# A change to a kernel

A Trainium2 kernel in raw Bass. Each change is traced through the code before it is run; then its result is given, and at the end why.

## The inputs

From the reference program:

~~~python
kernel_name = 'mk_seq_preln_d2_jaxref_r8_5ddeb3'
~~~

The reference program's inputs, by name, type and shape:

~~~text
L0_attn_hidden_states: float32 [2, 1024, 128]
L0_attn_q_w: float32 [128, 128]
L0_attn_k_w: float32 [128, 128]
L0_attn_v_w: float32 [128, 128]
L0_attn_b_w: float32 [128, 4]
L0_attn_qc_w: float32 [128, 1, 4]
L0_attn_kc_w: float32 [128, 1, 4]
L0_attn_vc_w: float32 [128, 1, 4]
L0_attn_fir_w1: float32 [128, 1, 1]
L0_attn_fir_w3: float32 [128, 1, 3]
L0_attn_fir_w7: float32 [128, 1, 7]
L0_attn_fir_w31: float32 [128, 1, 31]
L0_attn_mlp_w1: float32 [224, 128]
L0_attn_mlp_b1: float32 [128]
L0_attn_mlp_w2: float32 [128, 24]
L0_attn_mlp_b2: float32 [24]
L0_attn_gate_log_temp: float32 [4]
L0_attn_onorm_w: float32 [32]
L0_attn_o_w: float32 [128, 128]
L0_ffn_router_w: float32 [8, 128]
L0_ffn_router_b: float32 [8]
L0_ffn_gate_w: float32 [8, 512, 128]
L0_ffn_up_w: float32 [8, 512, 128]
L0_ffn_down_w: float32 [8, 128, 512]
L1_attn_Wq: float32 [128, 128]
L1_attn_bq: float32 [128]
L1_attn_Wk: float32 [128, 128]
L1_attn_bk: float32 [128]
L1_attn_Wv: float32 [128, 128]
L1_attn_bv: float32 [128]
L1_attn_Wo: float32 [128, 128]
L1_attn_bo: float32 [128]
L1_ffn_Wr: float32 [8, 128]
L1_ffn_W1: float32 [8, 128, 512]
L1_ffn_b1: float32 [8, 512]
L1_ffn_Wo: float32 [512, 128]
L1_ffn_bo: float32 [128]
L1_ffn_gamma: float32 [128]
L1_ffn_beta: float32 [128]
~~~

## The kernel

This version passes the check below. Parts that the changes do not touch are left out, as marked.

~~~python
import numpy as np
import concourse.bass as bass
import concourse.mybir as mybir
from concourse.alu_op_type import AluOpType as ALU
F32 = mybir.dt.float32
BF16 = mybir.dt.bfloat16
F16 = mybir.dt.float16
I32 = mybir.dt.int32
ACT = mybir.ActivationFunctionType
X = mybir.AxisListType.X
P = 128
B, L, D = 2, 1024, 128
T = B * L
NT = T // P
NTB = L // P
BLK = 512
# ... lines 17 to 23 stand in the diff
    return (n + 1) // 2 if dtype in (BF16, F16) else n
class Arena:
    def __init__(self, nc, words):
        self.t, self.words, self.top = nc.alloc_sbuf_tensor("arena", [P, words], F32), words, 0
    def reset(self):
        self.top = 0
    def take(self, shape, dtype=F32):
        at = self.top
        self.top += words_of(shape, dtype)
        assert self.top <= self.words, (self.top, self.words)
        return self.cut(at, shape, dtype)
    def cut(self, at, shape, dtype=F32):
# ... lines 36 to 45 left out
    def on(self, instruction, by=1):
# ... lines 47 to 49 left out
class Core:
    def __init__(self, nc):
        self.nc, self.mem, self.named = nc, {}, {}
        self.pe, self.dve, self.act, self.pool, self.sp = nc.tensor, nc.vector, nc.scalar, nc.gpsimd, nc.sync
        self.own_dve, self.own_act, self.own_pool = (Count(nc, "own_" + n) for n in ("dve", "act", "pool"))
        self.loads = Count(nc, "loads")
        self.psum = nc.alloc_psum_tensor("psum", [P, 8, BLK], F32)
# ... lines 57 to 69 left out
    def keep(self, name, shape, dtype=F32):
        self.mem[name] = self.nc.alloc_sbuf_tensor(name, shape, dtype)
    def sb(self, name, shape, dtype=F32):
        self.mem[name] = self.arena.take(shape, dtype)
        return self.mem[name]
    def load(self, name, source, shape, dtype=F32):
# ... lines 76 to 92 left out
def norm_rows(c, x, n):
    mv, rs, xn = c.mem["mv"], c.mem["rs"], c.mem["xn"]
    for t in range(n * TPB, (n + 1) * TPB):
        c.dve.tensor_scalar(xn[:, t, :], x[:, t, :], mv[:, t, 0:1], rs[:, t:t + 1],
                            ALU.subtract, ALU.mult).then_inc(c.sem("n_row"), 1)
def norm_pe(c, banks, blocks=range(NB)):
    pe, ps, k, xn, ident = c.pe, c.psum, c.turn, c.mem["xn"], c.mem["ident"]
# ... lines 100 to 106 left out
def norm_act(c, banks, out_at, blocks=range(NB)):
    act, ps, k, rs = c.act, c.psum, c.turn, c.mem["rs"]
# ... lines 109 to 111 left out
    for b in blocks:
        act.wait_ge(c.sem("n_turned"), NB * k + b + 1)
        act.copy(out_at(b), ps[:, banks[b % len(banks)], :]).then_inc(c.sem("n_xnt"), 1)
# ... lines 115 to 128 left out
    pe, ps, S = c.pe, c.psum, c.sem
# ... lines 130 to 137 left out
def route_pe(c, name, top):
    pe, ps, s, S = c.pe, c.psum, c.mem, c.sem
# ... lines 140 to 147 left out
        mm = pe.matmul(counts[:, (t + 1) * NE:], s["ones"][:], chosen[:, t, :].unsqueeze(1).broadcast_to([P, NT - t, NE]),
                       start=False, stop=t == NT - 1, skip_group_check=True)
    mm.then_inc(S(name + "_counted"), 1)
    step = 2 * TPB
    for q in range(0, TC, step):
        pe.wait_ge(S(name + "_lane"), q // step + 1)
        pe.wait_ge(S(name + "_carry"), q // step + 1)
# ... lines 155 to 160 left out
def choose_dve(c, name, bias, top):
    s, dve, own, ps, S = c.mem, c.dve, c.own_dve, c.psum, c.sem
# ... lines 163 to 167 left out
    dve.tensor_copy(s["values"][:], s["number"][:]).then_inc(S(name + "_values"), 1)
# ... lines 169 to 188 left out
    else:
# ... lines 190 to 193 left out
        dve.tensor_tensor(l2[:], l2[:], l1[:], ALU.subtract).then_inc(S(name + "_gap"), 1)
def spots_dve(c, name, top, masks):
    s, dve, own, ps, S = c.mem, c.dve, c.own_dve, c.psum, c.sem
    n, TC = columns_of(top), top * NT
    lanes, tiles_at = ps[:, 4, 0:P], ps[:, 4, P:P + n]
    row, pick2, whole = (s[v] for v in ("row", "pick2", "whole"))
# ... lines 200 to 207 left out
    step = 2 * TPB
    groups = [slice(q, q + step) for q in range(0, TC, step)]
    for r in groups:
        dve.tensor_tensor(at_tile[:, r, :], tile_of[:, r].unsqueeze(2).broadcast_to([P, step, n]),
                          tiles_at.unsqueeze(1).broadcast_to([P, step, n]), ALU.is_equal).then_inc(S(name + "_tile"), 1)
    for r in groups:
        dve.tensor_tensor(at_lane[:, r, :], lane_of[:, r].unsqueeze(2).broadcast_to([P, step, P]),
                          lanes.unsqueeze(1).broadcast_to([P, step, P]), ALU.is_equal).then_inc(S(name + "_lane"), 1)
def counts_of(c):
    ps = c.psum
    return ps[:, 3, 0:NT * NE].rearrange("p (t e) -> p t e", e=NE), ps[:, 3, NT * NE:(NT + 1) * NE]
def route0_dve(c):
    name, s, dve, own, ps, S = "f0", c.mem, c.dve, c.own_dve, c.psum, c.sem
    n = width_of(2)
    choose_dve(c, name, s["f0_rb"], 2)
    more, tiles, begin, end, below = (s[v] for v in ("more", "tiles", "begin", "end", "below"))
    before, count = counts_of(c)
# ... lines 225 to 231 left out
    dve_step(c, dve.scalar_tensor_tensor(s["row"][:], begin[:].unsqueeze(1).broadcast_to([P, NT, NE]), float(P), before, ALU.mult, ALU.add))
    spots_dve(c, name, 2, (s["first"][:, 0:NT, :], s["second"][:]))
    after, owner, expert = s["after"], s["owner"], s["expert"]
# ... lines 235 to 240 left out
    dve.tensor_scalar(s["source"][:], s["signed"][:], T - 1, None, ALU.bitwise_and).then_inc(S(name + "_sourced"), 1)
# ... lines 242 to 249 left out
    name, s, dve, own, ps, S = "f1", c.mem, c.dve, c.own_dve, c.psum, c.sem
    choose_dve(c, name, None, 1)
    begin, below, begun, first_tile, rank = (s[v] for v in ("begin", "below", "more", "tiles", "rank"))
    before, count = counts_of(c)
# ... lines 254 to 257 left out
    dve_step(c, dve.tensor_tensor(s["row"][:], begin[:].unsqueeze(1).broadcast_to([P, NT, NE]), before, ALU.add))
# ... lines 259 to 264 left out
    after, owner, steps, tile, place = (s[v] for v in ("after", "owner", "steps", "tile", "place"))
# ... lines 266 to 277 left out
def route_pool(c, name, top):
    s, pool, S = c.mem, c.pool, c.sem
    n, step, values = columns_of(top), 2 * TPB, s["values"]
    pool.wait_ge(S(name + "_values"), 1)
    for q in range(0, top * NT, step):
        r = slice(q, q + step)
        pool.wait_ge(S(name + "_tile"), q // step + 1)
# ... lines 285 to 300 left out
        self.pair, self.slot, self.turn = self.t % 2, self.t % SLOTS, self.t // SLOTS
        self.there = 0 <= self.t < n
def experts0_pe(c):
    name, pe, ps, m, S = "f0", c.pe, c.psum, c.mem, c.sem
# ... lines 305 to 339 left out
def experts0_dve(c):
    name, dve, ps, m, S = "f0", c.dve, c.psum, c.mem, c.sem
# ... lines 342 to 346 left out
    for s in range(n + 2):
        x0, u, d = (Lag(s, lag, n) for lag in range(3))
        if x0.there:
# ... lines 350 to 352 left out
            dve.tensor_copy(m["e_w"][:, x0.pair, 0:F], merged(m["e_up"][:, bass.ds(e, 1), 0:F])).then_inc(picked, 1)
            dve.wait_ge(turned, x0.t + 1)
            dve.tensor_copy(xt[:, x0.pair, :], ps[:, 6, 0:P]).then_inc(copied, 1)
        if u.there:
            dve.wait_ge(again, u.t + 1)
            dve.wait_ge(acted, u.t + 1)
            dve.tensor_tensor(h[:, u.pair, :], sg[:, u.pair, :], ps[:, 2 + u.pair, :], ALU.mult).then_inc(hidden, 1)
        if d.there:
# ... lines 361 to 363 left out
            dve.tensor_copy(y[:, d.slot, :], ps[:, 5 + 2 * d.pair, 0:P]).then_inc(ready, 1)
def experts0_act(c):
    name, act, ps, m, S = "f0", c.act, c.psum, c.mem, c.sem
# ... lines 367 to 370 left out
    for s in range(n + 1):
        x0, u = Lag(s, 0, n), Lag(s, 1, n)
        if x0.there:
# ... lines 374 to 376 left out
            act.copy(m["e_w"][:, x0.pair, F:2 * F], merged(m["e_up"][:, bass.ds(e, 1), F:2 * F])).then_inc(picked2, 1)
        if u.there:
            act.wait_ge(up, u.t + 1)
            act.activation(sg[:, u.pair, :], ps[:, u.pair, :], ACT.Silu).then_inc(acted, 1)
def experts0_pool(c, src, dst):
    name, pool, m, S = "f0", c.pool, c.mem, c.sem
# ... lines 383 to 414 left out
    n, at = columns_of(top), TABLES_AT
# ... lines 416 to 426 left out
    for mem, shape in (("lower", [P, NE * NE]), ("lanes", [P, P]), ("order", [P, NE])):
# ... lines 428 to 435 left out
    for name, shape in (("lo", [P, NT, NE]), ("wide", [P, NT, 32]), ("eq", [P, NT, NE]), ("best", [P, NT]),
                        ("pick", [P, NT, NE]), ("l1", [P, NT]), ("l2", [P, NT]), ("g1", [P, NT]),
                        ("begin", [P, NE]), ("end", [P, NE]), ("below", [P, NE, NE]),
                        ("row", [P, NT, NE]), ("pick2", [P, top, NT, NE]),
                        ("e_h", [P, 2, F])):
        c.sb(name, shape)
    for name, shape in (("first", [P, NT + 1, NE]), ("second", [P, NT, NE]), ("sel", [P, NT + 1, NE]), ("ones", [P, P]),
                        ("earlier_b", [P, P])):
        c.sb(name, shape, BF16)
    for name, shape in (("at_lane", [P, top * NT, P]), ("at_tile", [P, top * NT, n]), ("carry", [P, top * NT, n]),
                        ("values", [P, top * NT])):
        c.sb(name, shape, F16)
    c.sb("more", [P, NE], I32)
    c.sb("tiles", [P, NE], I32)
# ... lines 450 to 459 left out
    for name, shape in (("e_w", [P, 2, 2 * F]), ("e_up", [P, NE, 2 * F]), ("after", [1, n, NE]), ("owner", [1, n]), ("e_x", [P, GATHERED, D]), ("e_xt", [P, 2, P]),
                        ("e_sg", [P, 2, F]), ("e_y", [P, SLOTS, D]), ("e_back", [P, 2, NT, D]), ("g", [P, 2, NT]),
                        ("shift", [P, n]), ("to_spare", [P, n]), ("e_down", [P, NE, F])):
# ... lines 463 to 469 left out
    at = slice(n * TPB, (n + 1) * TPB)
    c.sp.dma_start(c.rows_x.rearrange("(p t) d -> p t d", p=P)[:, at, :], c.mem["xn"][:, at, :]).then_inc(c.sem("f0_rows"), 16)
def rows1_sp(c, part, blocks):
    at = slice(blocks[0] * TPB, (blocks[-1] + 1) * TPB)
    to = c.pairs.rearrange("(t p) (k d) -> p t k d", p=P, d=D)[:, at, part, :]
    c.sp.dma_start(to, c.mem[("xn", "x")[part]][:, at, :]).then_inc(c.sem("f1_rows"), 16)
# ... lines 476 to 481 left out
    c.weights, c.rows = 32, 16 * NB
# ... lines 483 to 486 left out
    dve, own, S = c.dve, c.own_dve, c.sem
# ... lines 488 to 496 left out
        at = slice(n * TPB, (n + 1) * TPB)
# ... lines 498 to 544 left out
    for name, shape in (("e_w", [P, W_SLOTS, F + FC]), ("rank", [P, NE]), ("after", [P, PASSES, NE]), ("owner", [P, PASSES]), ("tile", [P, PASSES]),
                        ("place", [P, PASSES]), ("mask", [P, PASSES]), ("e_x", [P, NT, 2 * D]), ("e_xt", [P, NT, P]),
                        ("e_down", [P, 1, F]), ("f1_v", [P, NT]), ("f1_r", [P, NT]), ("f1_e", [P, NT]), ("f1_half", [P, 1])):
# ... lines 548 to 557 left out
    m, dve, own, ps, S = c.mem, c.dve, c.own_dve, c.psum, c.sem
# ... lines 559 to 571 left out
    tiles = {0: tile_of_pass(c, dve, 0)}
# ... lines 573 to 590 left out
        at = slice(*GROUPS[g])
# ... lines 592 to 594 left out
        at = slice(*GROUPS[g])
# ... lines 596 to 629 left out
def ffn1_act(c):
    m, act, ps, S = c.mem, c.act, c.psum, c.sem
    w, h, rs = m["e_w"], m["e_h"], m["rs"]
    act.wait_ge(S("n_turned"), NB * (c.turn + 1))
    act.copy(xnt_block(c)(3), ps[:, 6, :]).then_inc(S("n_xnt"), 1)
# ... lines 635 to 637 left out
    def pick(p):
# ... lines 639 to 641 left out
        act.copy(w[:, p % W_SLOTS, :], merged(m["e_up"][:, bass.ds(experts[p], 1), :])).then_inc(S("f1_picked"), 1)
# ... lines 643 to 660 left out
        at = slice(*GROUPS[g])
# ... lines 662 to 665 left out
    pool, m, S = c.pool, c.mem, c.sem
    xs = m["e_x"]
    at = slice(3 * TPB, NT)
# ... lines 669 to 685 left out
        at = slice(*GROUPS[g])
# ... lines 687 to 697 left out
    pe, ps, m, S = c.pe, c.psum, c.mem, c.sem
# ... lines 699 to 702 left out
        mm = pe.transpose(ps[:, 6, j * P:(j + 1) * P], m["xn"][:, 3 * TPB + j, :], m["ident"][:])
# ... lines 704 to 714 left out
    tiles = {0: tile_of_pass(c, pe, 0)}
# ... lines 716 to 760 left out
NH, HD = 16, 8
NG = 4
HG = NH // NG
PAIRS = 7
KR = PAIRS * HD
KA = KR + 3
S1B = 64
QH = L // BLK
# ... lines 769 to 790 stand in the diff
def bank_of(i):
    return i % 3 if i < FIVE else ((5, 6) + tuple((FIVE + k) % 3 for k in range(3)))[(i - FIVE) % 5]
def before_in_bank(i):
    return max((k for k in range(max(0, i - 5), i) if bank_of(k) == bank_of(i)), default=None)
def attn1_memory(c, w):
    c.sb("a1_part", [P, 4, 3, BLK], BF16)
    c.sb("a1_v", [P, NT, D])
    c.sb("a1_q", [P, NG, QH, HG, BLK], BF16)
    c.sb("a1_p", [P, 3 * HG, BLK])
# ... lines 800 to 813 stand in the diff
    pool_step(c, pool.memset(c.mem["a1_k"][32:64].rearrange("p g h t -> p (g h t)").bitcast(F32), two))
    pool_step(c, pool.memset(c.mem["a1_va"][:], 0.0))
# ... lines 816 to 825 stand in the diff
        at += words_of(shape, F32)
        c.ahead.on(c.sp.dma_start(c.mem["a1_" + name][:], source.partition_broadcast(P) if whole else source), 16)
    assert at <= TABLES_AT
def tile_at(n):
    return n // 32, n % 32 // 16, n % 16 // 4, n % 4
def tiles_before(u):
    return [n for n in (2 * u + AHEAD, 2 * u + AHEAD + 1) if n < TILES]
def attn1_pe(c):
    pe, ps, m, S = c.pe, c.psum, c.mem, c.sem
    xnT, q, kk, va, pt, o = m["xnT"], m["a1_q"], m["a1_k"], m["a1_va"], m["a1_p"], m["a1_o"]
# ... lines 836 to 855 left out
    def max_half(n, half):
        g, qh, h, qt = tile_at(n)
        k, bank = g % NG, 3 + 2 * (n % 2)
        if half == 0:
# ... lines 860 to 868 left out
            if n >= 2:
                pe.wait_ge(S("a1_red"), n - 1)
        rows = slice(S1B, S1B + KR)
        mm = pe.matmul(ps[:, bank + half, :], q[rows, k, qh, h, qt * P:(qt + 1) * P],
                       kk[rows, k, h, half * BLK:(half + 1) * BLK], start=True, stop=True)
        if half == 1:
            mm.then_inc(S("a1_s1"), 1)
    def free_bank(i):
        if before_in_bank(i) is not None:
            pe.wait_ge(S("a1_exp"), before_in_bank(i) + 1)
        elif i >= FIVE:
            pe.wait_ge(S("a1_red"), TILES)
    def turn_rows(e):
        i = TAKEN["rows", e]
        pe.wait_ge(S("a1_split"), e + 1)
        if e == 0:
# ... lines 885 to 923 stand in the diff
    project(2)
    norm_pe(c, NORM_BANKS, (2, 3))
    project_v(0)
    project_v(1)
    project(3)
    project_v(2)
    project_v(3)
    for n in LATER:
        project(n)
# ... lines 933 to 939 stand in the diff
        for i, n in enumerate(beside or (None, None)):
            for half in range(2):
# ... lines 942 to 955 stand in the diff
        for j in range(TPB):
            mm = pe.transpose(ps[:, TURNED[b], j * P:(j + 1) * P], c.mem["xn"][:, b * TPB + j, :], m["ident"][:])
        mm.then_inc(S("n_turned"), 1)
def attn1_dve(c, x):
    dve, own, ps, m, S = c.dve, c.own_dve, c.psum, c.mem, c.sem
    mx, part = m["a1_mx"], m["a1_part"]
# ... lines 962 to 976 left out
    def subtract(n, third):
        t, p2 = m["a1_t"][:, n], part[:, n]
        dve.wait_ge(S(("a1_h0", "a1_h1")[third - 1]), n + 1)
        if third == 1:
            dve.tensor_tensor(t[:, 1, :], t[:, 0, :], p2[:, 0, :], ALU.subtract).then_inc(S("a1_r1d"), 1)
        else:
# ... lines 983 to 991 stand in the diff
    project(0)
    project(1)
    project(2)
    subtract(1, 1)
    subtract(2, 1)
    subtract(1, 2)
    subtract(2, 2)
# ... lines 999 to 1001 left out
    o, rd, halves, rows = m["a1_o"], m["a1_rd"], G * QH, m["xn"][:].rearrange("p t d -> p (t d)")
    def turn_pair(k):
# ... lines 1004 to 1006 left out
        sums = rd[:].rearrange("p k t -> p (k t)")
        dve.wait_ge(S("a1_o"), 2 * k + 2)
# ... lines 1009 to 1015 left out
    def turn(n):
# ... lines 1017 to 1020 left out
        if n < halves - 1:
            dve.wait_ge(S("a1_o"), n + 1)
            dve_step(c, dve.transpose(m["a1_ob"][:, k, :], o[:, n, :]))
        else:
            dve.wait_ge(S("a1_pv"), G * U)
            dve_step(c, dve.transpose(m["a1_ob"][:, k, :], ps[:, 7, :]))
        dve_step(c, dve.reciprocal(rd[:, k, :], ob[:, :, HD]))
        own.on(dve.tensor_tensor(oc[:, :, g * HD:(g + 1) * HD], ob[:, :, 0:HD],
                                 rd[:, k, :].unsqueeze(2).broadcast_to([P, BLK // 32, HD]), ALU.mult))
    def turn_back(b):
        dve.wait_ge(own.sem, own.n)
        dve.transpose(m["xnT"][:, b * BLK:(b + 1) * BLK], rows[:, b * BLK:(b + 1) * BLK]).then_inc(S("a1_back"), 1)
    def add_out(b):
        dve.wait_ge(S("a1_out"), b + 1)
        xb = x[:, b * TPB:(b + 1) * TPB, :]
        dve.tensor_tensor(xb, xb, ps[:, 3 + b % 2, :].rearrange("p (t d) -> p t d", d=D), ALU.add).then_inc(S("a1_added"), 1)
        dve.wait_ge(S("a1_added"), b + 1)
        norm_stats(c, x, b)
    dve.wait_ge(S("a1_biased"), 1)
    for k in range(NG):
        turn_pair(k)
    turn_back(0)
    turn_back(1)
    turn_pair(NG)
    turn_pair(NG + 1)
    add_out(0)
    turn_pair(NG + 2)
# ... lines 1048 to 1060 left out
def attn1_act(c, x):
    act, ps, m, S = c.act, c.psum, c.mem, c.sem
    pt, o = m["a1_p"], m["a1_o"]
    norm_act(c, NORM_BANKS, xnt_block(c), (0, 1))
    act.wait_ge(c.ahead.sem, c.ahead.n)
    def leading(n):
        if n >= 4:
            act.wait_ge(S(f"a1_st{n - 4}"), 48)
            if n - 4 < FIRST:
                act.wait_ge(S(f"a1_sf{n - 4}"), 48)
        act.wait_ge(S("a1_r0"), n + 1)
        act.copy(m["a1_part"][:, n % 4, 0, :], m["a1_t"][:, n % 4, 0, :]).then_inc(S("a1_h0"), 1)
    def following(n):
        if n in DVE_UNITS:
            act.wait_ge(S("a1_r1d"), n)
        else:
            act.wait_ge(S("a1_r1"), 1 if n == 0 else n - 1)
        act.copy(m["a1_part"][:, n % 4, 1, :], m["a1_t"][:, n % 4, 1, :]).then_inc(S("a1_h1"), 1)
# ... lines 1079 to 1085 left out
        for k, bank in enumerate(BANKS[n]):
# ... lines 1087 to 1089 left out
    def project_v(b):
        act.wait_ge(S("a1_vp"), b + 1)
        act.copy(m["a1_v"][:, b * TPB:(b + 1) * TPB, :], ps[:, 3 + b, :].rearrange("p (t d) -> p t d", d=D)).then_inc(S("a1_v"), 1)
# ... lines 1093 to 1097 left out
    following(1)
    following(2)
    project_v(0)
    project_v(1)
    leading(3)
    project_v(2)
    project_v(3)
    biased(6)
    biased(5)
# ... lines 1107 to 1122 stand in the diff
            act.wait_ge(S("a1_s2"), i + 1)
# ... lines 1124 to 1136 stand in the diff
        if u > 1 and u % NTB == 1:
            act.wait_ge(S("a1_pv"), u - 1)
            act.copy(o[:, u // NTB - 1, :], ps[:, 7, :]).then_inc(S("a1_o"), 1)
    table_ahead(c)
    rs, most, last = c.mem["rs"], slice(0, 3 * TPB), slice(3 * TPB, NT)
# ... lines 1142 to 1149 left out
    act.copy(xnt_block(c)(0), ps[:, TURNED[0], :]).then_inc(S("n_xnt"), 1)
    act.wait_ge(S("n_var"), c.turn + 2)
    act.activation(rs[:, last], rs[:, last], ACT.Sqrt).then_inc(S("n_root"), 1)
    for b in (1, 2):
        act.wait_ge(S("n_turned"), NB * (c.turn + 1) + b + 1)
        act.copy(xnt_block(c)(b), ps[:, TURNED[b], :]).then_inc(S("n_xnt"), 1)
def pool_step(c, instruction):
    c.own_pool.on(instruction)
    c.pool.wait_ge(c.own_pool.sem, c.own_pool.n)
def attn1_pool(c, x):
# ... lines 1160 to 1170 stand in the diff
        pool.wait_ge(S("a1_r2"), k + 1)
    def rotate(n):
        what, b = UNITS1[n]
        lpos, t = (b * BLK) % L, m["a1_t"][:, n % 4]
        pool.wait_ge(S(f"a1_b{n}"), 1)
# ... lines 1176 to 1179 left out
    def values(st):
        k, b = st % NG, st // NG
        if st >= NG:
            pool.wait_ge(S("a1_pv"), (st - NG + 1) * U)
        at = slice(k * HG * HD, (k + 1) * HG * HD)
        pool.tensor_tensor(va[:, :, k * HG:(k + 1) * HG, 0:HD],
                           v[:, b * NTB:(b + 1) * NTB, at].rearrange("p t (h d) -> p t h d", d=HD),
                           m["a1_bv"][:, at].rearrange("p (h d) -> p h d", d=HD).unsqueeze(1).broadcast_to([P, NTB, HG, HD]),
# ... lines 1188 to 1196 stand in the diff
        pool_step(c, pool.tensor_copy(msp[:, 0, :], mn[:, 0]))
        pool_step(c, pool.tensor_tensor(mn[:, 1], mn[:, 0], msp[:, 0, :], ALU.subtract))
# ... lines 1199 to 1226 stand in the diff
        at = slice(b * TPB, (b + 1) * TPB)
        pool.tensor_tensor(x[:, at, :], x[:, at, :], m["late"][:].unsqueeze(1).broadcast_to([P, TPB, D]), ALU.add).then_inc(S("f1_beta"), 1)
def attn1_sp(c):
    nc, sp, m, S = c.nc, c.sp, c.mem, c.sem
    q, kk, mt = m["a1_q"], m["a1_k"], m["a1_mt"]
    scr = [nc.dram_tensor(f"scr_{n}", [NH, HD, PAIRS, T], BF16, kind="Internal").ap() for n in "qk"]
    def store(n, third, heads, sem):
# ... lines 1234 to 1240 left out
        at = slice(heads[0] * HD, heads[1] * HD)
        to = scr[what].rearrange("h d r t -> (h d) r t")[at, :, b * BLK:(b + 1) * BLK]
        rows = to[:, 3 * third:min(3 * third + 3, PAIRS), :] if what == 0 else to[:, third:PAIRS:3, :]
        part = m["a1_part"][at, n % 4, third, :].unsqueeze(1).broadcast_to([rows.shape[0], rows.shape[1], BLK])
        sp.dma_start(rows, part).then_inc(S(f"{sem}{n}"), 16)
    def store_all(n):
        for third in range(3):
            store(n, third, (0, NH), "a1_st")
    def load(what, base, k, at, to, sem):
        sp.dma_start(to, scr[what][k * HG:(k + 1) * HG, :, :, at].rearrange("h d r t -> (d r) h t")).then_inc(S(sem), 16)
    def load_q(base, k, b, qh, name):
        at = slice(b * L + qh * BLK, b * L + (qh + 1) * BLK)
        load(0, base, k, at, q[base:base + KR, k, qh], name)
    def group(base, g, name):
        k, b = g % NG, g // NG
        load(1, base, k, slice(b * L, (b + 1) * L), kk[base:base + KR, k], name)
# ... lines 1257 to 1265 stand in the diff
        for third in range(3):
            store(n, third, first, "a1_sf")
            if n == 0 and third < 2:
                store(n, third, others, "a1_st")
    for n in range(FIRST):
# ... lines 1271 to 1274 left out
        else:
            load(1, S1B, 0, block[b], kk[S1B:S1B + KR, 0, :, block[b]], "a1_first")
# ... lines 1277 to 1279 left out
            store(n, third, others, "a1_st")
    store_all(3)
    sp.wait_ge(S("a1_st3"), 48)
    load_q(S1B, 0, 0, 1, "a1_second")
# ... lines 1284 to 1315 stand in the diff
    attn1_act(c, x)
    attn1_dve(c, x)
    attn1_pool(c, x)
    tables_sp(c, w, "f1", 1)
    c.mem["e_up"] = c.arena.cut(UP_AT, [P, NE, F + FC])
    c.sp.wait_ge(c.sem("a1_va"), G)
# ... lines 1322 to 1326 left out
    rows1_sp(c, 1, range(3))
def attn1_layout(a, out):
    swap = np.arange(D).reshape(-1, 2)[:, ::-1].reshape(-1)
    for n in ("q", "k"):
# ... lines 1331 to 1337 stand in the diff
    f = np.float32
    inv = (f(1.0) / f(10000.0) ** (np.arange(0, HD, 2, dtype=f) / f(HD))).astype(f)
    ang = np.repeat(np.arange(L, dtype=f)[:, None] * inv[None, :], 2, axis=1).T
    sign = np.where(np.arange(HD) % 2 == 0, f(-1), f(1))[:, None]
    out["a1_cos"] = np.tile(np.cos(ang), (NH, 1)).astype(f)
    out["a1_sin"] = np.tile(np.sin(ang) * sign, (NH, 1)).astype(f)
H0, DK = 4, 32
CH = 32
NCH = L // CH
# ... lines 1347 to 1351 left out
W_, SUO = (0, 5), ((1, 2), (3, 4))
ORD = (0, 2, 1, 3)
# ... lines 1354 to 1375 left out
def attn0_memory(c, w, x_in):
    sp, x, S = c.sp, c.mem["x"], c.sem
    def first(name, source, shape):
        sp.dma_start(c.sb(name, shape)[:], source).then_inc(S("a0_l_" + name), 16)
    def rows(n):
        sp.dma_start(x[:, n * TPB:(n + 1) * TPB, :], block_of(x_in, n)).then_inc(S(f"x{n}"), 16)
# ... lines 1382 to 1392 left out
    for n, shape in (("diag", [P, CH]), ("fw", [P, 44]), ("sel", [P, S6, 32]), ("share", [P, P]), ("strict", [P, CH]), ("incl", [P, CH]),
                     ("fw1", [P, 1]), ("w1s", [P, D]), ("w1x", [D, D]), ("w2", [D, 24]), ("b1", [D, 1]), ("ow", [D, D]),
                     ("onorm", [D, 1]), ("heads", [P, P])):
# ... lines 1396 to 1463 left out
def attn0_sp(c):
# ... lines 1465 to 1467 left out
    for b in range(B):
        sp.wait_ge(S("a0_conv_out"), 2 * b + 2)
        for j in range(4):
            for g in range(H0):
                sp.dma_start(v4[32 * j:32 * j + 32, g, b, PAD + j:PAD + L],
                             br[32 * g:32 * g + 32, 5, b * L:b * L + L - j]).then_inc(S(f"a0_v4{b}"), 16)
# ... lines 1474 to 1476 left out
def attn0_pool(c):
# ... lines 1478 to 1504 left out
    pool.tensor_tensor(parts[:, 2, :], rest, parts[:, 1, :], ALU.subtract).then_inc(S("a0_tables"), 1)
    pool.wait_ge(S("a0_tables"), 1)
    for j in (0, 1):
        n = ORD[j]
        pool.wait_ge(S("a0_hc"), j + 1)
        pool.tensor_tensor(stt[:, n, :], stt[:, n, :], m["part"][:, n, :], ALU.add).then_inc(S("a0_hfull"), 1)
# ... lines 1511 to 1517 left out
    for j in (0, 1):
        t, to = tmp[:, j], fu[:, block_sl(ORD[j])]
# ... lines 1520 to 1534 left out
def attn0_dve(c, x):
    dve, own, ps, m, S = c.dve, c.own_dve, c.psum, c.mem, c.sem
    bt, tt, op, br, raw, am, xnd, asub = (m[n] for n in ("bt", "tt", "op", "br", "raw", "am", "xnd", "asub"))
    z2, csum, sbuf, st, uh, mv, rs = (m[n] for n in ("z2", "csum", "sbuf", "st", "uh", "mv", "rs"))
# ... lines 1539 to 1551 left out
    def rows(n):
        at = slice(n * TPB, (n + 1) * TPB)
        if n == NB - 1:
            dve.wait_ge(S("n_root"), 1)
        else:
            dve.wait_ge(S("a0_root"), n + 1)
        dve_step(c, dve.reciprocal(rs[:, at], rs[:, at]))
        norm_rows(c, x, n)
# ... lines 1560 to 1592 left out
    for b in range(B):
        dve.transpose(op[:, :, b, VBTOK, :], xnd[:, b * L:(b + 1) * L].rearrange("p (n i) -> p n i", i=CH)).then_inc(S("a0_tok"), 1)
# ... lines 1595 to 1658 left out
    def product(terms_of, out_of):
        terms, made, sums = terms_of(0), own.n, []
        for k in range(8):
            if k < 7:
                if k >= 2:
                    dve.wait_ge(own.sem, sums[k - 2])
                following, later = terms_of(k + 1), own.n
# ... lines 1666 to 1680 left out
    for n in range(NCH):
        bank = SUO[n % 2]
        for b in range(B):
            dve.wait_ge(S("a0_u"), n * B + b + 1)
            dve.transpose(uh[:, b, :], ps[:, bank[b], BU]).then_inc(S("a0_uh"), 1)
        for b in range(B):
            dve.wait_ge(S("a0_s"), n * B + b + 1)
            if n < NCH - 1:
                dve.transpose(st[:, b, :], ps[:, bank[b], BS]).then_inc(S("a0_sc"), 1)
        for b in range(B):
            dve.tensor_copy(delta[:, b, n, :], ps[:, bank[b], BO]).then_inc(S("a0_oc"), 1)
# ... lines 1692 to 1700 left out
    stt, sqb, fu, part, tmp, lo, mh = (m[n] for n in ("stt", "sqb", "fu", "part", "tmp", "a0_lo", "a0_m"))
    def logits(e):
# ... lines 1703 to 1706 left out
        mx = mh[:, 32 * e:32 * e + 32]
# ... lines 1708 to 1713 left out
        dve.tensor_tensor(lo6, lo6, mx.unsqueeze(2).broadcast_to([P, 32, S6]), ALU.subtract).then_inc(S("a0_lm"), 1)
    def weights(e):
        lo6 = lo[:, 8 * e:8 * e + 8, :].rearrange("p t (h s) -> p (t h) s", h=H0)
        mx = mh[:, 32 * e:32 * e + 32]
# ... lines 1718 to 1726 left out
        dve.tensor_tensor(parts[:, :, 2, :], rest, parts[:, :, 1, :], ALU.subtract).then_inc(S("a0_wts"), 1)
    logits(0)
    dve.wait_ge(S("a0_oc"), B * NCH)
    for j in (2, 3):
        n = ORD[j]
        dve.wait_ge(S("a0_stat"), 20 + j + 1)
        dve.tensor_tensor(stt[:, n, :], ps[:, SUMS[n], :], part[:, n, :], ALU.add).then_inc(S("a0_full"), 1)
# ... lines 1734 to 1745 left out
    def add_out(j):
        n = ORD[j]
        dve.wait_ge(S("a0_out"), j + 1)
        xb = x[:, n * TPB:(n + 1) * TPB, :]
        dve_step(c, dve.tensor_tensor(xb, xb, ps[:, OUT[j], :].rearrange("p (t d) -> p t d", d=D), ALU.add))
        norm_stats(c, x, n)
    for j in range(NB):
        sl, t = block_sl(ORD[j]), tmp[:, j]
        for u, s in enumerate(BRANCH):
# ... lines 1755 to 1762 left out
            to = fu[:, sl] if u == 0 else t[:, u - 1, :]
            dve.tensor_tensor(to, br[:, s, sl], ps[:, WB[k % 3], :], ALU.mult).then_inc(S("a0_mul"), 1)
# ... lines 1765 to 1782 left out
def attn0_act(c):
# ... lines 1784 to 1789 left out
    def turned_rows(n):
        act.wait_ge(S("n_turned"), n + 1)
        at = n % 2 * BLK
        act.copy(xp[:, n // 2, 3 + at:3 + at + BLK], ps[:, SSUM[n % 2], :]).then_inc(S("n_xnt"), 1)
# ... lines 1794 to 1808 left out
    def projected(n):
        for s, bank in enumerate(CONV[n % 2][1:]):
            act.wait_ge(S("a0_kv"), 2 * n + s + 1)
            act.copy(z2[:, s, n // 2, 3 + n % 2 * BLK:3 + n % 2 * BLK + BLK], ps[:, bank, :]).then_inc(S("a0_z2"), 1)
# ... lines 1813 to 1824 left out
    def filtered(n, i):
        act.wait_ge(S("a0_firm"), n * 3 + i + 1)
        act.copy(br[:, FIRS[i][0], block_sl(n)], ps[:, fir_bank(n, i), :]).then_inc(S("a0_fir"), 1)
# ... lines 1828 to 1848 left out
    def all_sums(n):
        act.wait_ge(S("a0_stat"), 5 * n + 5)
        act.copy(m["part"][:, n, :], ps[:, STAT[n % 2], :]).then_inc(S("a0_part"), 1)
# ... lines 1852 to 1889 left out
    def weight_rows(j):
        act.wait_ge(S("a0_turned"), j + 1)
        act.copy(m["turned"][0:72, j, :], ps[0:72, TB[j], :]).then_inc(S("a0_rows"), 1)
    def warm(k, function):
        act.activation(m["a0_warm"][:, k:k + 1], m["a0_one"][:], function)
    def beside(n):
# ... lines 1896 to 1906 left out
        if n == 20:
            act.wait_ge(S("a0_stat"), 21)
            act.copy(stt[:, 0, :], ps[:, SUMS[0], :]).then_inc(S("a0_hc"), 1)
        if n == 21:
            act.wait_ge(S("a0_stat"), 22)
            act.copy(stt[:, 2, :], ps[:, SUMS[2], :]).then_inc(S("a0_hc"), 1)
# ... lines 1913 to 2004 left out
def attn0_pe(c):
# ... lines 2006 to 2099 left out
    step = 0
# ... lines 2101 to 2127 left out
    sbuf, st, uh = m["sbuf"], m["st"], m["uh"]
# ... lines 2129 to 2147 left out
    def beside(n):
# ... lines 2149 to 2183 left out
    for n in range(NCH):
        bank = SUO[n % 2]
# ... lines 2186 to 2359 left out
def common_memory(c, w):
# ... lines 2361 to 2367 left out
    c.pairs = c.nc.dram_tensor("pairs", (T, 2 * D), F32).ap()
# ... lines 2369 to 2414 left out
~~~

## The check

Each version is built for the chip and then run in the instruction-level simulator with its race detector on. The run must end, and the outputs must be finite and agree with the reference within bounds. A version can fail by a data race, a semaphore race, a deadlock, NaN or inf, wrong values, a read of memory that it has not written, or a refusal by the build. The simulator fills memory that was never written with NaN and refuses most reads of bytes that still belong to an earlier tile.

## Change 1, to the kernel above

~~~diff
--- before.py
+++ after.py
@@ -17,7 +17,7 @@
 NB = T // BLK
 TPB = BLK // P
 TABLES_AT = 45672
-AHEAD_AT = TABLES_AT - 12376 - 3076
+AHEAD_AT = TABLES_AT - 12376 - 3204
 WORDS = 46192
 def words_of(shape, dtype):
     n = int(np.prod(shape[1:]))
@@ -769,22 +769,24 @@
 U = 2 * NTB
 G = B * NG
 TILES = 2 * U * G
-AHEAD = 22
+AHEAD = 14
+HP = HG // 2
+PARTS = 2 * QH * G
 UNITS1 = ((1, 0), (1, 1), (0, 0), (0, 1), (1, 2), (1, 3), (0, 2), (0, 3))
 DVE_UNITS = (1, 2)
 NORM_BANKS = (3, 4, 5, 6)
 FIRST = 3
 LATER = (4, 6, 5, 7)
 BANKS = ((0, 1), (2, 7), (0, 1), (2, 7), (0, 1), (5, 6), (3, 4), (2, 7))
-OUT_UNITS = {G * U - 6: 0, G * U - 4: 1, G * U - 1: 2}
+OUT_UNITS = {G * U - 2: 0, G * U - 1: 1}
 TURNED = (0, 1, 3)
 LAST_MAXIMA = (TILES - AHEAD + 1) // 2 + 1
 def evictions():
     out = [("rows", 0)]
     for n in range(G * U * HG):
         out.append(("score", n))
-        if n % HG == 1 and n // HG % NTB == NTB - 2 and n // HG + 2 < G * U:
-            out.append(("rows", (n // HG + 2) // NTB))
+        if n % HG == 1 and n // HG % 4 == 2 and n // HG + 2 < G * U:
+            out.append(("rows", (n // HG + 2) // 4))
     return out
 TAKEN = {item: i for i, item in enumerate(evictions())}
 FIVE = TAKEN["score", LAST_MAXIMA * HG]
@@ -800,14 +802,14 @@
     c.sb("a1_o", [P, B * NG * QH, BLK])
     c.mem["a1_t"] = c.mem["a1_o"][:, 8:16, :].rearrange("p (n k) t -> p n k t", k=2)
     c.sb("a1_mx", [P, 2, HG * 4])
-    c.sb("a1_mn", [P, 2, HG * 4])
+    c.sb("a1_mn", [P, 2, HP * 4])
     c.sb("a1_mt", [P, P], BF16)
     c.sb("a1_ob", [P, 2, BLK])
     c.sb("a1_rd", [P, 2, BLK // 32])
     c.sb("a1_off", [P, 3 * TPB])
 def attn1_ahead(c):
     pool, at = c.pool, AHEAD_AT
-    for name, shape, dtype in (("a1_k", [P, NG, HG, L], BF16), ("a1_va", [P, NTB, NH, 32], F32), ("a1_ms", [P, 3, HG * 4], BF16), ("a1_id", [P, P], BF16)):
+    for name, shape, dtype in (("a1_k", [P, NG, HG, L], BF16), ("a1_va", [P, NTB, NH, 32], F32), ("a1_ms", [P, 3, HP * 4], BF16), ("a1_id", [P, P], BF16)):
         c.mem[name] = c.arena.cut(at, shape, dtype)
         at += words_of(shape, dtype)
     two = float(np.frombuffer(np.array([0x3F803F80], np.uint32).tobytes(), np.float32)[0])
@@ -816,10 +818,10 @@
     pool_step(c, pool.memset(c.mem["a1_va"][:, :, :, HD:HD + 1], 1.0))
     pool_step(c, pool.tensor_copy(c.mem["a1_id"][:], c.mem["ident"][:]))
 def attn1_loads(c, w):
-    at = TABLES_AT - 3076
+    at = TABLES_AT - 3204
     c.ahead = Count(c.nc, "ahead")
     for name, shape, whole in (("wq", [D, D], False), ("wqs", [D, D], False), ("wk", [D, D], False), ("wks", [D, D], False),
-                               ("wv", [D, D], False), ("wo", [D, D], False), ("bcol", [D, 4], False), ("bv", [P, D], True),
+                               ("wv", [D, D], False), ("wo", [D, 2, D], False), ("bcol", [D, 4], False), ("bv", [P, D], True),
                                ("bo", [P, D], True), ("cos", [D, L], False), ("sin", [D, L], False)):
         source = w["a1_" + name]
         c.mem["a1_" + name] = c.arena.cut(at, shape)
@@ -885,39 +887,45 @@
             pe.wait_ge(S("a1_b4"), 1)
             pe.wait_ge(S("a1_b7"), 1)
         free_bank(i)
-        pe.matmul(ps[0:3 * HG * 4, bank_of(i), 0:P], m["a1_ms"][:].rearrange("p i a -> p (i a)"), m["a1_id"][:],
+        pe.matmul(ps[0:3 * HP * 4, bank_of(i), 0:P], m["a1_ms"][:].rearrange("p i a -> p (i a)"), m["a1_id"][:],
                   start=True, stop=True).then_inc(S("a1_s2"), 1)
-    def scores(u, h):
-        st, qh, kb = u // U, u % U // NTB, u % NTB
-        k, i = st % NG, TAKEN["score", u * HG + h]
-        if h == 0 and u % U == 0:
+    def scores(u, i):
+        st, qh, pair, kp = u // U, u % U // NTB, u % NTB // 4, u % 4
+        k, at, h, kb = st % NG, TAKEN["score", u * HG + i], HP * pair + i % HP, 2 * kp + i // HP
+        if i == 0 and u % U == 0:
             pe.wait_ge(S(f"a1_two{st}"), 3 * 16)
-        if h == 0 and kb == 0:
-            pe.wait_ge(S(f"a1_mrow{qh}"), 16 * (st + 1))
-        free_bank(i)
-        pe.matmul(ps[:, bank_of(i), :], kk[0:KA, k, h, kb * P:(kb + 1) * P],
+        if i == 0 and kp == 0:
+            pe.wait_ge(S(f"a1_mrow{2 * qh + pair}"), 16 * (st + 1))
+        free_bank(at)
+        pe.matmul(ps[:, bank_of(at), :], kk[0:KA, k, h, kb * P:(kb + 1) * P],
                   q[0:KA, k, qh, h, :], start=True, stop=True).then_inc(S("a1_s2"), 1)
-    def values(u, half=None):
-        st, qh, kb = u // U, u % U // NTB, u % NTB
-        at = slice(0, BLK) if half is None else slice(half * (BLK // 2), (half + 1) * (BLK // 2))
-        if half != 1:
-            if kb == 0:
-                pe.wait_ge(S("a1_va"), st + 1)
-                if u >= NTB:
-                    pe.wait_ge(S("a1_o"), u // NTB)
-            pe.wait_ge(S("a1_exp"), TAKEN["score", u * HG + HG - 1] + 1)
-        for h in range(HG):
-            mm = pe.matmul(ps[32 * h:32 * h + 32, 7, at], va[:, kb, (st % NG) * HG + h, :],
-                           pt[:, (u % 3) * HG + h, at], start=kb == 0 and half != 1, stop=kb == NTB - 1, skip_group_check=True)
-        if half != 0:
+    def values(u, step):
+        st, pair, kp = u // U, u % NTB // 4, u % 4
+        kb = 2 * kp + step
+        if kb == 0:
+            pe.wait_ge(S("a1_va"), st + 1)
+            if pair == 0 and u >= NTB:
+                pe.wait_ge(S("a1_o"), u // NTB)
+        pe.wait_ge(S("a1_exp"), TAKEN["score", u * HG + HP * step + HP - 1] + 1)
+        to = slice(pair * (BLK // 2), (pair + 1) * (BLK // 2))
+        for half in range(2):
+            for j in range(HP):
+                r, h = 32 * (j + HP * half), HP * pair + j
+                mm = pe.matmul(ps[r:r + 32, 7, to], va[:, kb, (st % NG) * HG + h, :],
+                               pt[:, (u % 3) * HG + HP * step + j, half * (BLK // 2):(half + 1) * (BLK // 2)],
+                               start=kb == 0, stop=kb == NTB - 1, skip_group_check=True)
+        if step == 1:
             mm.then_inc(S("a1_pv"), 1)
     def project_out(b):
         pe.wait_ge(S("a1_back"), b + 1)
         if b >= 2:
             pe.wait_ge(S("a1_added"), b - 1)
         for j in range(TPB):
-            mm = pe.matmul(ps[:, 3 + b % 2, j * D:(j + 1) * D], xnT[:, (b * TPB + j) * P:(b * TPB + j + 1) * P],
-                           m["a1_wo"][:], start=True, stop=True)
+            half = slice(64 * (j // 2), 64 * (j // 2) + 64)
+            for pair in range(2):
+                at = b * BLK + pair * (BLK // 2) + j % 2 * P
+                mm = pe.matmul(ps[:, 3 + b % 2, j * D:(j + 1) * D], xnT[half, at:at + P], m["a1_wo"][half, pair, :],
+                               start=pair == 0, stop=pair == 1, skip_group_check=True)
         mm.then_inc(S("a1_out"), 1)
     project(0)
     project(1)
@@ -933,7 +941,7 @@
     for n in range(AHEAD):
         max_half(n, 0)
         max_half(n, 1)
-        if n == 2 * NTB + 2:
+        if n == NTB + 2:
             turn_rows(0)
     for u in range(G * U):
         beside = tiles_before(u)
@@ -942,14 +950,16 @@
                 if n is not None:
                     max_half(n, half)
                 scores(u, 2 * i + half)
-            if u >= 2 and (beside or i == 0):
-                values(u - 2, i if beside else None)
-            if i == 0 and u % NTB == NTB - 2 and u + 2 < G * U:
-                turn_rows((u + 2) // NTB)
+            if u >= 2:
+                values(u - 2, i)
+            if i == 0 and u % 4 == 2 and u + 2 < G * U:
+                turn_rows((u + 2) // 4)
         if u in OUT_UNITS:
             project_out(OUT_UNITS[u])
-    values(G * U - 2)
-    values(G * U - 1)
+    for u in (G * U - 2, G * U - 1):
+        values(u, 0)
+        values(u, 1)
+    project_out(2)
     project_out(3)
     for b in range(3):
         pe.wait_ge(S("a1_nrow"), TPB * (b + 1))
@@ -983,9 +993,9 @@
             dve.tensor_tensor(p2[:, 2, :], t[:, 1, :], p2[:, 1, :], ALU.subtract).then_inc(S("a1_r2d"), 1)
     def max_tile(n):
         g, qh, h, qt = tile_at(n)
-        bank, e = 3 + 2 * (n % 2), 2 * g + qh
-        if n % 16 == 0 and e >= 2:
-            dve.wait_ge(S("a1_mn"), e - 1)
+        bank, e = 3 + 2 * (n % 2), n // 8
+        if n % 8 == 0 and e >= 4:
+            dve.wait_ge(S("a1_mn"), e - 3)
         dve.wait_ge(S("a1_s1"), n + 1)
         dve.tensor_reduce(mx[:, qh, h * 4 + qt:h * 4 + qt + 1],
                           ps[:, bank:bank + 2, :].rearrange("p a b -> p (a b)"), X, ALU.max).then_inc(S("a1_red"), 1)
@@ -1107,16 +1117,16 @@
     following(3)
     biased(4)
     biased(7)
-    for n in (4, 5):
-        leading(n)
-        following(n)
+    leading(4)
+    following(4)
     def rows(e):
         i = TAKEN["rows", e]
         act.wait_ge(S("a1_s2"), i + 1)
         if e:
-            act.wait_ge(S(f"a1_mrow{(e - 1) % 2}"), 16 * ((e - 1) // 2 + 1))
-        act.copy(m["a1_mt"][0:3 * HG * 4, :], ps[0:3 * HG * 4, bank_of(i), 0:P]).then_inc(S("a1_exp"), 1)
+            act.wait_ge(S(f"a1_mrow{(e - 1) % 4}"), 16 * ((e - 1) // 4 + 1))
+        act.copy(m["a1_mt"][0:3 * HP * 4, :], ps[0:3 * HP * 4, bank_of(i), 0:P]).then_inc(S("a1_exp"), 1)
     rows(0)
+    leading(5)
     for u in range(G * U):
         for h in range(HG):
             i = TAKEN["score", u * HG + h]
@@ -1124,13 +1134,15 @@
             if h == 0 and u >= 3:
                 act.wait_ge(S("a1_pv"), u - 2)
             act.activation(pt[:, (u % 3) * HG + h, :], ps[:, bank_of(i), :], ACT.Exp, scale=float(HD) ** -0.5).then_inc(S("a1_exp"), 1)
-            if h == 1 and u % NTB == NTB - 2 and u + 2 < G * U:
-                rows((u + 2) // NTB)
+            if h == 1 and u % 4 == 2 and u + 2 < G * U:
+                rows((u + 2) // 4)
         if u == 0:
+            following(5)
+        if u == 4:
             leading(6)
-        if u == 2:
+        if u == 5:
             following(6)
-        if u == 9:
+        if u == 8:
             leading(7)
         if u == 10:
             following(7)
@@ -1160,11 +1172,13 @@
     pool, own, m, S = c.pool, c.own_pool, c.mem, c.sem
     va, v, mx, mn, msp = m["a1_va"], m["a1_v"], m["a1_mx"], m["a1_mn"], m["a1_ms"]
     pool.wait_ge(c.ahead.sem, c.ahead.n)
-    def subtract(n):
-        k = 0 if n == 0 else n - 2
+    def subtract_first(n):
         t, part = m["a1_t"][:, n % 4], m["a1_part"][:, n % 4]
         pool.wait_ge(S("a1_h0"), n + 1)
         pool.tensor_tensor(t[:, 1, :], t[:, 0, :], part[:, 0, :], ALU.subtract).then_inc(S("a1_r1"), 1)
+    def subtract_second(n):
+        k = 0 if n == 0 else n - 2
+        t, part = m["a1_t"][:, n % 4], m["a1_part"][:, n % 4]
         pool.wait_ge(S("a1_r1"), k + 1)
         pool.wait_ge(S("a1_h1"), n + 1)
         pool.tensor_tensor(part[:, 2, :], t[:, 1, :], part[:, 1, :], ALU.subtract).then_inc(S("a1_r2"), 1)
@@ -1188,9 +1202,9 @@
                            ALU.add).then_inc(S("a1_va"), 1)
         pool.wait_ge(S("a1_va"), st + 1)
     def split_rows(e):
-        k = e % 2
-        pool.wait_ge(S("a1_red"), 16 * (e + 1))
-        pool.tensor_scalar(mn[:, 0], mx[:, k, :], -1.0, None, ALU.mult).then_inc(S("a1_mn"), 1)
+        at = slice(8 * (e % 2), 8 * (e % 2) + 8)
+        pool.wait_ge(S("a1_red"), 8 * (e + 1))
+        pool.tensor_scalar(mn[:, 0], mx[:, e // 2 % 2, at], -1.0, None, ALU.mult).then_inc(S("a1_mn"), 1)
         pool.wait_ge(S("a1_mn"), e + 1)
         if e:
             pool.wait_ge(S("a1_s2"), TAKEN["rows", e - 1] + 1)
@@ -1199,28 +1213,39 @@
         pool_step(c, pool.tensor_copy(msp[:, 1, :], mn[:, 1]))
         pool.tensor_tensor(msp[:, 2, :], mn[:, 1], msp[:, 1, :], ALU.subtract).then_inc(S("a1_split"), 1)
         pool.wait_ge(S("a1_split"), e + 1)
-    subtract(0)
-    subtract(3)
+    subtract_first(0)
+    subtract_second(0)
+    subtract_first(3)
+    subtract_second(3)
     rotate(4)
-    subtract(4)
+    subtract_first(4)
+    subtract_second(4)
     pool.wait_ge(S("a1_v"), NB)
-    for st in range(NG):
-        values(st)
+    values(0)
+    split_rows(0)
     rotate(5)
-    subtract(5)
-    split_rows(0)
+    subtract_first(5)
+    split_rows(1)
+    subtract_second(5)
     rotate(6)
-    subtract(6)
-    split_rows(1)
+    values(1)
+    subtract_first(6)
+    split_rows(2)
+    subtract_second(6)
     rotate(7)
-    subtract(7)
-    split_rows(2)
+    values(2)
+    values(3)
+    split_rows(3)
+    subtract_first(7)
+    subtract_second(7)
+    split_rows(4)
+    split_rows(5)
     pool.tensor_tensor(x[:], x[:], m["a1_bo"][:].unsqueeze(1).broadcast_to([P, NT, D]), ALU.add).then_inc(S("a1_biased"), 1)
     pool.wait_ge(S("a1_biased"), 1)
-    for e in range(3, 2 * G):
+    for e in range(6, PARTS):
         split_rows(e)
-        if e >= 6 and e % 2 == 0 and e // 2 + 1 < G:
-            values(e // 2 + 1)
+        if e >= 12 and e % 4 == 0 and e // 4 + 1 < G:
+            values(e // 4 + 1)
     pool.wait_ge(S("late"), 16)
     for b in range(3):
         pool.wait_ge(S("a1_nrow"), TPB * (b + 1))
@@ -1257,9 +1282,10 @@
         for qh in range(QH):
             load_q(base, k, b, qh, name)
     def max_rows(e):
-        g, qh = e // 2, e % 2
+        g, qh, pair = e // 4, e // 2 % 2, e % 2
         sp.wait_ge(S("a1_exp"), TAKEN["rows", e] + 1)
-        sp.dma_start(q[KR:KA, g % NG, qh].rearrange("i h t -> i (h t)"), mt[0:3 * HG * 4, :]).then_inc(S(f"a1_mrow{qh}"), 16)
+        sp.dma_start(q[KR:KA, g % NG, qh, HP * pair:HP * pair + HP].rearrange("i h t -> i (h t)"),
+                     mt[0:3 * HP * 4, :]).then_inc(S(f"a1_mrow{e % 4}"), 16)
     block = [slice(b * BLK, (b + 1) * BLK) for b in range(QH)]
     first, others = (0, HG), (HG, NH)
     for n in range(FIRST):
@@ -1284,32 +1310,38 @@
     for n in range(FIRST):
         sp.wait_ge(S(f"a1_st{n}"), 48)
     group(0, 0, "a1_two0")
+    max_rows(0)
+    store_all(4)
     group(S1B, 1, "a1_one1")
-    max_rows(0)
+    max_rows(1)
+    store_all(5)
     group(0, 1, "a1_two1")
+    max_rows(2)
+    store_all(6)
     group(S1B, 2, "a1_one2")
-    store_all(4)
-    max_rows(1)
+    max_rows(3)
     group(0, 2, "a1_two2")
-    store_all(5)
+    store_all(7)
+    max_rows(4)
     group(S1B, 3, "a1_one3")
-    max_rows(2)
+    max_rows(5)
     group(0, 3, "a1_two3")
-    store_all(6)
-    store_all(7)
-    for e in range(3, 2 * G):
+    max_rows(6)
+    for e in range(7, PARTS):
         max_rows(e)
-        if e == 3:
+        if e == 7:
             for n in range(4, 8):
                 sp.wait_ge(S(f"a1_st{n}"), 48)
-        if e % 2 == 1 and e // 2 + 3 < G:
-            g = e // 2 + 3
+        if e % 4 == 3 and e // 4 + 3 < G:
+            g = e // 4 + 3
             sp.wait_ge(S("a1_s1"), 32 * (g - NG + 1))
             group(S1B, g, f"a1_one{g}")
+        if e % 4 == 0 and e // 4 + 2 < G:
+            g = e // 4 + 2
             sp.wait_ge(S("a1_pv"), U * (g - NG + 1))
             group(0, g, f"a1_two{g}")
-    for qh in range(2):
-        sp.wait_ge(S(f"a1_mrow{qh}"), 16 * G)
+    for k in range(4):
+        sp.wait_ge(S(f"a1_mrow{k}"), 16 * G)
 def attn1(c, w, x):
     attn1_sp(c)
     attn1_pe(c)
@@ -1331,7 +1363,8 @@
         out[f"a1_w{n}"] = a[f"L1_attn_W{n}"].T
         out[f"a1_w{n}s"] = a[f"L1_attn_W{n}"][swap].T
     out["a1_wv"] = a["L1_attn_Wv"].T
-    out["a1_wo"] = a["L1_attn_Wo"].T.reshape(NG, HG, HD, D).transpose(1, 0, 2, 3).reshape(D, D)
+    wo = a["L1_attn_Wo"].T.reshape(NG, 2, HP, HD, D).transpose(2, 0, 3, 1, 4).reshape(D // 2, 2, D)
+    out["a1_wo"] = np.concatenate([wo, wo], 0)
     bq, bk = a["L1_attn_bq"], a["L1_attn_bk"]
     out["a1_bcol"] = np.stack([bq, bq[swap], bk, bk[swap]], 1)
     out["a1_bv"], out["a1_bo"] = a["L1_attn_bv"], a["L1_attn_bo"]
~~~

### Trace

1. The diff, hunk by hunk.
- `AHEAD_AT`: 128 words lower.
- `AHEAD` 22 to 14; new `HP`=2, `PARTS`=32; `OUT_UNITS` becomes {126:0, 127:1}; `evictions` places a rows item every 4 units.
- `a1_mn` and `a1_ms` shrink to 8 columns per part.
- `a1_wo` becomes [D,2,D]; loads start at `TABLES_AT - 3204`.
- PE: `turn_rows` emits 24 rows; `scores`, `values` and `project_out` are re-indexed (bank 7; banks 3 and 4); the unit loop and tail change.
- DVE: `max_tile` uses e=n//8.
- ACT: `rows` uses four `a1_mrow` semaphores; leading/following 5 and 6 and `leading(7)` move.
- Pool: `subtract` is cut in two; splits and values are reordered.
- SP: `max_rows` writes two heads; stores and group loads are reordered; the final waits change.
- Layout: `wo` is permuted and stacked twice.

2. Space. Loads: five 128-word weights 640, `wo` 256, `bcol` 4, `bv` and `bo` 256, cos and sin 2048; total 3204, exactly the constant. Ahead tiles: `a1_k` 8192, `a1_va` 4096, `a1_ms` 12, `a1_id` 64; total 12364, below 12376. The printed `attn1_memory` sums to 28828 words if it starts at zero; `AHEAD_AT` is 45672-12376-3204 = 30092. These do not meet. The top of the ffn0 layout is in omitted lines, so it is not judged.

3. Do PE and ACT take evictions in the same order? `evictions` inserts rows after score 1 of units 2, 6, ..., 122, giving e = 1..31; with e=0 that is 32. PE calls `turn_rows((u + 2) // 4)` after i==0, that is after scores 0 and 1; ACT calls `rows` after h==1. Unit 126 gives 128, not below `G * U`. The orders match, so `a1_s2` and `a1_exp` count the same items.

4. `LAST_MAXIMA` = 243//2+1 = 122. The last unit with tiles is 120 (254, 255). Banks 5 and 6 therefore join at unit 122, and their first use has no predecessor and waits `a1_red` 256. Item FIVE+2 returns to the bank of FIVE-3, inside the five-item window. Closed.

5. Score and value indices. Unit 5: st 0, qh 0, pair 1, kp 1. Items 0..3 give (h,kb) = (2,2),(3,2),(2,3),(3,3). ACT writes `pt` slot (u%3)*4+item; `values` reads `HP * step + j`, the same item, with `va[:, kb, ...]` at kb=2kp+step. The wait is the exp of item 2*step+1. Slot reuse: at u, ACT waits `a1_pv` u-2, meaning units through u-3; the increment is on step 1's last matmul.

6. Bank 7. Quadrant j+2*half receives one matmul per kb; columns are pair*256 onward. Does pair 1's `start=kb == 0` damage pair 0? The Trainium skill's PSUM page says the start clears has_written bits over the bank and quadrant, not data. Pair 0 is finished at kb 7 in unit 8m+3, before pair 1 starts at 8m+4. Its data stays. The next qh's pair 0 waits `a1_o` u//8; ACT copies after `a1_pv` 8m. The later pair 1 follows that wait in PE order. Closed.

7. Output layout. DVE transposes keep the quadrant and the column block, so `xnT` holds rows 32*(j+2*half)+8g+d and columns pair*256+q%256. `project_out` for token tile 3 takes rows 64..127 and columns pair*256+128. `wo` row j*32+g*8+d with a pair axis comes from transpose(2,0,3,1,4) of (g,pair,j,d,D). This is correct, and the copy at rows 64..127 matches the operand start. Each j opens with start at pair 0 and adds at pair 1 before the next start. Values are right.

8. Is the bank shared by two row tiles? j=1 reads rows 0..63 and j=2 reads rows 64..127, both writing bank `3 + b % 2` on all partitions with no wait between them. The PSUM page says two TensorE writes from different row tiles into one bank and quadrant must be kept apart and can raise a collision on silicon. The columns are disjoint, and both writes sit on one in-order engine. Whether the simulator's detector flags a pair within PE is not shown by any printed line. This stays open as the main risk.

9. Maxima. Part e uses `mx[:, e//2%2, 8*(e%2)..]`; `max_tile` writes h*4+qt with pair at 8*pair, the same cell. Four parts fit, so tile 32 (e=4) waits `a1_mn` 1, the read of part 0. Part e needs tile 8e+7, issued by unit 4e-4, while `turn_rows(e)` runs at 4e-2. Part 0 needs tiles 0..7 and is turned after tile 10. Closed.

10. Row DMA. `mt[0:24]` is (i, h, qt) by 128; the destination is q[56:59, k, qh, 2 heads], 3 by 1024; counts and order agree. PE waits `a1_mrow{2*qh+pair}` 16*(st+1), matching e%4 and g=e//4. ACT waits for DMA e-1 before rewriting `mt`. Final waits: 8 DMAs on each semaphore, 128 = 16*G. The overwrite of group g-4's max rows comes after the exp of rows e, later than that group's scores.

11. Start-up hang? ACT finishes `following(4)`, then waits in `rows(0)`. Pool reaches `split_rows(0)` after both halves of subtract 4 and `values(0)`; it needs `a1_red` 8, from prologue tiles. PE turns, ACT copies, SP sends `max_rows(0)`. Pool's `rotate(5)` then frees `leading(5)`. After unit 0 `following(5)` needs `a1_r1` 4 (0, 3, 4, 5): it comes from `subtract_first(5)`, placed before `split_rows(1)`. That split needs tile 15, issued in unit 0. Closed.

12. Units 2 to 10. Pool's `subtract_first(6)` waits ACT's `leading(6)` after unit 4. Unit 4 needs `a1_mrow1`, hence split 1, already done, and SP's `max_rows(1)`, which precedes `store_all(5)`. `following(6)` after unit 5 needs `a1_r1` 5, then `split_rows(2)` needs tile 23 (unit 4); unit 6 turns it. `split_rows(3)` needs tile 31 (unit 8), and unit 8 needs `a1_mrow2`, sent after `store_all(5)`, whose `a1_r2` came after unit 0. `leading(7)` after unit 8 has `rotate(7)` behind it; `following(7)` after unit 10 needs `subtract_first(7)`, which `split_rows(3)` does not block. `split_rows(4)` needs tile 39 at unit 12; unit 14 turns it. No cycle.

13. Later groups. Tile 128 comes at unit 57; `a1_one4` is issued at e=7 (rows at unit 26) after `a1_s1` 32. `a1_two4` is issued at e=8 after `a1_pv` 16 and is needed at unit 64. The last: g=7 at e=19 and e=20, units 74 and 78, needed at units 105 and 112. Pool `values(7)` at e=24 waits `a1_pv` 64, long met.

14. Tail. `project_out(0)` at unit 126 needs `a1_back` 1, which rests on halves 0..7. `project_out(2)` now follows `values(127)`, which depends only on exps, so DVE's wait for `a1_pv` 128 cannot close a loop with it. Some DVE tail lines are omitted; the printed waits are consistent.

15. Weighing. Indices, counts and space close, and no wait cycle appears. The riskiest access is `project_out` with two row tiles into one bank: the values are closed by the `wo` permutation and the start/stop pairs, while the collision of step 8 stays possible rather than certain. The bank 7 reuse is closed by `pair == 0 and u >= NTB`. The forecast is a pass, with a bank conflict as the main alternative.

Verdict before the run: it passes the check (chance of passing: 68 in 100).

### Result

The version failed with a data race.

~~~text
PsumBankConflict: PSUM bank conflict (core 0): PE WRITE(psum) and the earlier PE WRITE(psum) both use PSUM bank 3, partitions 0-31, and nothing orders them: the earlier instruction is PE instruction #4432 and engine PE is only synchronized with PE instructions through #4411. PSUM collision: two Tensor Engine matmuls from different row tiles (stationary operands at SBUF partitions 0 and 64, tiling mode 64x128) write the same PSUM bank quadrant (partitions 0-127 and 0-127) without ordering. The PE array runs different row tiles of one tiling mode concurrently; on trn2 this is NRT error 1004 (PSUM_COLLISION) at 4 or more fp32 columns per matmul and silently wrong sums at 1-2 columns.
Prior Instruction I-11836 :  PE Matmult out=[dt.float32@psum_set+1664:[[4096, 128], [1, 128]]] in=[dt.float32@arena_set+43236:[[46192, 64], [1, 128]], dt.float32@xnT_set+384:[[2056, 64], [1, 128]]] start_tensor_calc=False stop_tensor_calc=True tile_size=(64, 128) tile_position=(0, 0) 
Current Instruction I-11837 :  PE Matmult out=[dt.float32@psum_set+1792:[[4096, 128], [1, 128]]] in=[dt.float32@arena_set+2999396:[[46192, 64], [1, 128]], dt.float32@xnT_set+131584:[[2056, 64], [1, 128]]] start_tensor_calc=True stop_tensor_calc=False tile_size=(64, 128) tile_position=(64, 0) 
~~~

## Trying a fix

Step 8 of the trace found this. PE #4432 (I-11837, `j` = 2, SBUF partition 64) and I-11836 (`j` = 1, partition 0) are its two row tiles in bank 3. A repair needs a PE wait on the completion of `j` = 1 before `j` = 2, for each `b`.

~~~diff
--- before.py
+++ after.py
@@ -923,4 +923,7 @@
         for j in range(TPB):
             half = slice(64 * (j // 2), 64 * (j // 2) + 64)
+            if j == 2:
+                mm.then_inc(S("a1_low_rows"), 1)
+                pe.wait_ge(S("a1_low_rows"), b + 1)
             for pair in range(2):
                 at = b * BLK + pair * (BLK // 2) + j % 2 * P
~~~

Every block now finishes both matmuls of `j` = 1 before row tile 64 starts, in bank 3 and in bank 4. The count rises once per block in the order 0, 1, 2, 3, so `b + 1` is met by PE alone and closes no cycle. `a1_out` keeps its counts, and reuse of a bank still waits for `a1_added`. The risks are one more semaphore and a fault in the tail or in the values that this stop hid. Chance of passing: 77 in 100.

The patched version passed the check.

The run confirms that the wait orders the two row tiles and that no second fault lay behind them; the patched version was not run on a chip. The patch cures the fault and gives up only the overlap between the row tiles of a block. The try's cause gives "PE #4432 (I-11837, `j` = 2"; the message gives #4432 to the earlier instruction, I-11836 with `j` = 1. The try also says that a repair needs a PE wait; writing the two row tiles to different banks would remove the shared bank as well.

## Why change 1 failed

The rule comes from the message, and the Trainium skill's PSUM page agrees: two TensorE writes from different row tiles of one tiling mode must not be in flight together in one bank and quadrant. Before the change `project_out` took all 128 rows of `xnT` and `a1_wo`, so it had only one row tile. A chip is harmed: the page gives error 1004 from 4 fp32 columns per matmul, and here there are 128.

The trace in hindsight. Step 8 named the exact pair and quoted the deciding rule. It then leaned on "The columns are disjoint, and both writes sit on one in-order engine" and left the pair open. Neither excuses it: the rule is by bank and quadrant, not by column, and the PSUM page's exemption for column tiles on disjoint partitions does not fit these two, which both write all 128 partitions. The `half` slices and the shared `3 + b % 2` settled it before the run. Step 15 then ranked an unordered pair as merely possible.

Step 7 checked only values; its remark that the copy at rows 64..127 matches the operand start was the moment to ask which row tile that makes.

Step 12 says `split_rows(3)` does not block `subtract_first(7)`. It stands before it in Pool's program, so it does; the wait ends because tile 31 is issued in unit 8, before `following(7)` after unit 10.

To carry over. When a change slices a matmul's contraction into partition ranges, list each matmul's operand start partition and tiling mode beside its PSUM bank and quadrants: different row tiles of one tiling mode must not write one bank and quadrant unordered, even on disjoint columns of one engine's queue; move them to different banks, or put a wait for completion or an explicit drain between them.
